# A change to a kernel

A Trainium2 kernel in raw Bass. Each change is traced through the code before it is run; then its result is given, and at the end why.

## The inputs

The reference program's inputs, by name, type and shape:

~~~text
x: float32 [6250, 512]
src: int32 [100000]
dst: int32 [100000]
node_vec1: float32 [6250, 1]
L0_gnn_W1: float32 [512, 8]
L0_gnn_b1: float32 [8]
L0_gnn_gamma: float32 [8]
L0_gnn_beta: float32 [8]
L0_gnn_W2: float32 [8, 512]
L0_gnn_b2: float32 [512]
L0_ffn_w_gate: float32 [1408, 512]
L0_ffn_w_up: float32 [1408, 512]
L0_ffn_w_down: float32 [512, 1408]
L1_gnn_alpha: float32 []
L1_gnn_W: float32 [512, 512]
L1_gnn_b: float32 [512]
L1_ffn_switch_w: float32 [16, 512]
L1_ffn_switch_b: float32 [16]
L1_ffn_expert_w: float32 [16, 512, 512]
L1_ffn_expert_b: float32 [16, 512]
~~~

## The kernel

This version passes the check below. Parts that the changes do not touch are left out, as marked.

~~~python
import concourse.bass as bass
from concourse import mybir
from contextlib import ExitStack
F32 = mybir.dt.float32
F32R = mybir.dt.float32r
BF16 = mybir.dt.bfloat16
F16 = mybir.dt.float16
I32 = mybir.dt.int32
I16 = mybir.dt.int16
U32 = mybir.dt.uint32
ALU = mybir.AluOpType
ACT = mybir.ActivationFunctionType
AX = mybir.AxisListType.X
ds = bass.ds
P = 128
N = 6250
D = 512
DK = D // P
NT = -(-N // P)
LAST = N - (NT - 1) * P
G = 7
E = 100000
EB = 7
EP = 112
C = EB * EP
U = 20
# ... lines 27 to 34 left out
Q = 7
# ... lines 36 to 44 left out
AHEAD = 3
# ... lines 46 to 50 left out
HT = -(-NT // 2)
# ... lines 52 to 56 left out
DX = max(CX, CN * Q)
RING = 4
BY_R = -(-(1 << 16) // RING)
assert all(n * BY_R >> 16 == n // RING for n in range(256))
LANDING = 4
# ... lines 62 to 67 stand in the diff
F = 1408
FB = F // P
NX = 16
CAP = int(1.2 * N / NX)
ET = -(-CAP // P)
XW = D + 4
FIRST = 64
EPS = 1e-5
# ... lines 76 to 78 left out
class Steps:
    def __init__(self, eng, sem):
        self.eng, self.sem, self.n, self.i, self.per = eng, sem, 0, None, 0
    def body(self, i, per, first=0):
# ... lines 83 to 86 left out
    def step(self, ins):
        ins.then_inc(self.sem, 1)
        if self.i is None:
            self.n += 1
            self.eng.wait_ge(self.sem, self.n)
        else:
            self.k += 1
            self.eng.wait_ge(self.sem, self.i * self.per + (self.start + self.k))
def bc(ap, shape):
    return ap.to_broadcast(list(shape))
def wait_alone(eng, sem, value, fence):
    eng.wait_ge(sem, value)
    eng.sem_inc(fence, 1)
def gather_units(nc, pool, table, srcT, msg, landed, msg_ready, first=0):
    def arrived(u):
        pool.wait_ge(landed[u % 2], ((u - first) // 2 + 1) * V * 16)
        pool.sem_inc(msg_ready, V // VS)
    for u in range(first, CV):
        for c in range(u * V, (u + 1) * V):
            nc.gpsimd.indirect_dma_start(msg[:, c, :], None, table,
                                         bass.IndirectOffsetOnAxis(ap=srcT[:, c:c + 1], axis=0)).then_inc(landed[u % 2], 16)
# ... lines 108 to 124 left out
def build_unit(nc, dve, c0, units, units_done, dstT, first, numbers, rel, onehot, msg, rest, mstage, split, related, ready, used, msg_ready):
    with dve.Fori(0, units) as b:
# ... lines 127 to 131 left out
        nc.vector.tensor_copy(hi, msg[:, at, :]).then_inc(split, 1)
# ... lines 133 to 140 left out
        full = (P, U // 2, P, 2)
# ... lines 142 to 152 left out
def build_units_beside(nc, dve, t, ahead, units_done, room, ranges, numbers, rel, pairs, related, ready, used):
    c0, units = range_loaded(nc, dve, ahead)
    dve.reg_mov(room, 1)
    with dve.Fori(0, units):
# ... lines 157 to 159 left out
        full = (P, U // 2, P, 2)
# ... lines 161 to 204 left out
        last = nc.tensor.matmul(acc[j * HX:(j + 1) * HX, :], zerob[:], identb[:], start=False, stop=True)
    return last
GROUPS = ((0, 1, 2, 3), (4, 5, 6))
def groups(loop, part):
    def run(steps, body, g):
        ks = GROUPS[g]
        for step, j in steps:
# ... lines 212 to 215 left out
    first = {(FB - 1, 0.5): [(part.prepare, 0)], (FB - 1, 2): [(part.build, 0)]}
# ... lines 217 to 274 left out
class Part:
    def __init__(self, gate=nothing, up=nothing, low=nothing, down=nothing, prepare=nothing, build=nothing, sums=nothing, layer1=nothing,
                 stats=nothing, scale=nothing, norm=nothing, turn=nothing, residual=nothing, stats_rows=nothing, scale_rows=nothing,
# ... lines 278 to 280 left out
        self.prepare = prepare
        self.build, self.sums, self.layer1 = build, sums, layer1
# ... lines 283 to 289 stand in the diff
            return ctx.enter_context(nc.sbuf_tensor(name, shape, dt))
        def pb(ctx, name, shape, dt):
            return ctx.enter_context(nc.psum_tensor(name, shape, dt))
        stage_sems = []
        def sem(name):
            stage_sems.append(nc.alloc_semaphore(name=name))
            return stage_sems[-1]
# ... lines 297 to 300 left out
        def dram(name, shape, dt):
            return nc.dram_tensor(name, shape, dt, kind="Internal").ap()
# ... lines 303 to 313 left out
        ident = sb(whole, "ident", [P, P], F32)
        identb = sb(whole, "identb", [P, P], BF16)
        iota = sb(whole, "iota", [P, P], F32)
        srcT = sb(whole, "srcT", [P, C], I32)
        dstT = sb(whole, "dstT", [P, DX], I16)
# ... lines 319 to 331 left out
        lanes4 = sb(convs, "lanes4", [P, 4], F32)
        scaling = sb(convs, "scaling", [P, 2], F32)
# ... lines 334 to 354 stand in the diff
            pres = sb(ctx, "pres", [EP, 3, EB, NT], F32)
            cid = sb(ctx, "cid", [EP, 2, EB], F32)
            span = sb(ctx, "span", [EP, 2, NT], F32)
# ... lines 358 to 375 stand in the diff
            top = sb(ctx, "top_a", [P, 2], F32)
            bits = sb(ctx, "bits", [1, 4], I32)
            one = sb(ctx, "one", [1, P], F32)
            lane = sb(ctx, "lane_a", [P, 2], I32)
            HU = 14
            HG = C // (G * HU)
            HB = 4
# ... lines 383 to 416 stand in the diff
                sp.dma_start(extremes.rearrange("m (p b) -> p m b", p=EP), mm[:]).then_inc(s["ext_out"], 16)
                sp.wait_ge(s["ranges"], 1)
                sp.dma_start(lasts, row[0:1, 0, :]).then_inc(s["ext_out"], 16)
                sp.wait_ge(s["lows"], 1)
                sp.dma_start(lo_rows.rearrange("(p c) q -> p (c q)", p=EP), low_b[:]).then_inc(s["ext_out"], 16)
                sp.wait_ge(s["highs"], 1)
                sp.dma_start(hi_rows.rearrange("(p c) q -> p (c q)", p=EP), high_b[:]).then_inc(s["ext_out"], 16)
                sp.wait_ge(s["ext_out"], 64)
                sp.wait_ge(s["hid1"], 1)
                sp.dma_start(hid1_rows.rearrange("(p t) f -> p t f", t=NT), packed[:]).then_inc(s["stored"], 16)
                sp.wait_ge(s["stored"], 16)
# ... lines 428 to 439 stand in the diff
                               allow_small_or_imprecise_dtypes=True)
                nc.gpsimd.iota(cid[:, 1, :], [[-1, EB]], base=1000, channel_multiplier=-EB,
                               allow_small_or_imprecise_dtypes=True)
# ... lines 443 to 450 stand in the diff
                nc.gpsimd.memset(lanes4[:, 2:3], 1.0)
                nc.gpsimd.iota(lanes4[:, 0:1], [[0, 1]], base=0, channel_multiplier=-1, allow_small_or_imprecise_dtypes=True)
                nc.gpsimd.iota(lanes4[:, 3:4], [[0, 1]], base=P, channel_multiplier=1, allow_small_or_imprecise_dtypes=True)
                own.step(nc.gpsimd.memset(outside4[:], 0.0))
                for c in range(4):
                    own.step(nc.gpsimd.affine_select(out=outside4[:, c], in_=outside4[:, c], compare_op=ALU.not_equal, fill=OUTSIDE, base=c * HQ,
                                                     pattern=[[0, H], [1, HT]], channel_multiplier=-1))
                pool.sem_inc(s["lanes"], 1)
# ... lines 459 to 488 stand in the diff
                        dve.wait_ge(s["hist_used"], n - HB + 1)
                    lo_pairs, hi_pairs = (ids_[:, n * HU:(n + 1) * HU].rearrange("p (g j) -> p g j", j=2).unsqueeze(2) for ids_ in (lo_b, hi_b))
                    nc.vector.tensor_tensor(ol[:, n % HB], bc(number2[:].unsqueeze(1), (P, HP, P, 2)), bc(lo_pairs, (P, HP, P, 2)),
                                            ALU.is_equal).then_inc(s["ol"], 1)
# ... lines 493 to 498 stand in the diff
                    own.step(nc.vector.tensor_reduce(mm[:, 1, :], hi_f[:], AX, ALU.max))
                def spans():
                    full = (EP, EB, NT)
                    tiles = bc(iota[0:EP, 0:NT].unsqueeze(1), full)
                    own.step(nc.vector.tensor_tensor(pres[:, 0], bc(mm[:, 0, :].unsqueeze(2), full), tiles, ALU.is_le))
                    own.step(nc.vector.tensor_tensor(pres[:, 1], bc(mm[:, 1, :].unsqueeze(2), full), tiles, ALU.is_ge))
# ... lines 505 to 508 left out
                    dve.sem_inc(s["span"], 1)
                def span_rows():
                    dve.wait_ge(s["span_ps"], 1)
                    nc.vector.tensor_reduce(spanr[:], pL[0][0:2 * NT, 0:EP], AX, ALU.max).then_inc(s["spanr"], 1)
                def tile_ranges():
                    dve.wait_ge(s["row_ps"], 1)
# ... lines 515 to 522 left out
                    own.step(nc.vector.tensor_single_scalar(rowi[0:1, 1, :], rowi[0:1, 0, :], 16, ALU.arith_shift_right))
                    own.step(nc.vector.tensor_copy(r[5], rowi[0:1, 1, :]))
                    own.step(nc.vector.scalar_tensor_tensor(r[4], r[5], float(UNITS), r[2], ALU.mult, ALU.add))
                    own.step(nc.vector.memset(ranges[0:1, NT:NT + 1], UNITS))
# ... lines 527 to 584 stand in the diff
                dve.wait_ge(s["top_ps"], 1)
# ... lines 586 to 595 stand in the diff
                own.step(nc.vector.tensor_tensor(packed[:, :, H:H2], scaled1[:], packed[:, :, 0:H], ALU.subtract))
                dve.sem_inc(s["hid1"], 1)
                fill_table(nc, table1, packed)
                own.step(nc.vector.tensor_scalar_max(invdeg[:], pD[:, 0:NT], 1.0))
                own.step(nc.vector.reciprocal(invdeg[:], invdeg[:]))
# ... lines 601 to 675 stand in the diff
                    n = i * HG + m
                    pe.wait_ge(s["ol"], n + 1)
                    pe.wait_ge(s["oh"], n + 1)
# ... lines 679 to 696 stand in the diff
        ffn = whole.enter_context(ExitStack())
        wgu_hi = sb(ffn, "wgu_hi", [P, 2 * FB, DK, P], F32R)
# ... lines 699 to 703 left out
        s = {n: sem("b_" + n) for n in (
            "numbered ext_in small_in wq signs ps hi lo_done dve msg onehot used agg var std hid2 stored halves "
            "tail picked d_wq d_signs d_ps d_hi d_lo d_out evens odds besides prod reduced far related staged fetched pool tables".split())}
        w_in = sem("b_w_in")
        wd_in = sem("b_wd_in")
        lo_in = [sem(f"b_lo_in{j}") for j in range(LP)]
        hi_in = [sem(f"b_hi_in{j}") for j in range(2)]
        landed = [sem(f"b_landed{h}") for h in range(2)]
        with ExitStack() as ctx:
# ... lines 713 to 716 left out
            var = sb(ctx, "bvar", [P, NT], F32)
            rstd = sb(ctx, "rstd", [P, NT], F32)
            nw = sb(ctx, "bnw", [P, NT], F32)
# ... lines 720 to 728 left out
            numbers = number2[:]
# ... lines 730 to 766 left out
            def _(sp):
# ... lines 768 to 803 left out
                for g in range(M):
# ... lines 805 to 808 left out
                    for back in (0, 5):
                        kind, i = piece_at(g, back)
# ... lines 811 to 830 left out
            def _(dve):
                own = Steps(dve, s["dve"])
                def quantize(size, sign, q, n, signs, done):
                    full = (P, n, P)
                    total, scale, half = (sc[:, j, 0:n] for j in range(3))
# ... lines 836 to 890 left out
                for g in range(M):
# ... lines 892 to 896 left out
                    for back in (5, 3, 0):
                        kind, i = piece_at(g, back)
# ... lines 899 to 916 left out
                lists = ext[0:1].rearrange("a m (u q) -> a m u q", q=Q)
# ... lines 918 to 960 left out
                full = (P, NT, H)
# ... lines 962 to 968 left out
                own.step(nc.vector.tensor_reduce(mean[:], agg[:], AX, ALU.add))
                own.step(nc.vector.tensor_scalar_mul(mean[:], mean[:], 1.0 / H))
                tt(agg[:], agg[:], per_node(mean), ALU.subtract)
# ... lines 972 to 978 stand in the diff
                tt(agg[:], agg[:], gamma_, ALU.mult)
# ... lines 980 to 988 left out
            def _(act):
# ... lines 990 to 1005 left out
                def down(i, m):
# ... lines 1007 to 1010 left out
                    nc.scalar.copy(wdT[:, 0, g, :], pW[:, m % 2, 0:g.stop - g.start, :]).then_inc(s["d_hi"], 1)
                def low(p):
# ... lines 1013 to 1015 left out
                    nc.scalar.activation(far[:], lo8[:, p % LP, :], ACT.Abs, bias=lanes4[:, 0:1]).then_inc(s["far"], 1)
# ... lines 1017 to 1019 left out
                    nc.scalar.activation(los[:, p % LP, 0, :], far[:], ACT.Relu, bias=lanes4[:, 2:3], scale=-1.0).then_inc(s["evens"], 1)
                def high(q):
# ... lines 1022 to 1024 left out
                    nc.scalar.activation(beside[:, q % 2, :], hi4[:, q % 2, :], ACT.Abs, bias=lanes4[:, 1:2]).then_inc(s["besides"], 1)
                def upper_half(q):
                    act.wait_ge(s["reduced"], (q + 1) * MB)
                    nc.scalar.copy(msg[:, q * 4 * MB:(q + 1) * 4 * MB, 0:H], picked[:, q % 2]).then_inc(s["halves"], 1)
# ... lines 1029 to 1035 left out
                for g in range(M):
# ... lines 1037 to 1042 left out
                    for back in (4, 1):
                        kind, i = piece_at(g, back)
# ... lines 1045 to 1067 left out
            def _(pe):
                def products(g):
# ... lines 1070 to 1074 left out
                    for k in range(4):
                        into = pG[g % AHEAD][:, k // 2, k % 2 * H * HT:(k % 2 + 1) * H * HT]
# ... lines 1077 to 1103 left out
                for g in range(M):
                    for back in (4, 1):
                        kind, i = piece_at(g, back)
# ... lines 1107 to 1130 left out
        x_in = [sem(f"c_x_in{k}") for k in range(G)]
# ... lines 1132 to 1134 left out
        with ExitStack() as ctx:
# ... lines 1136 to 1138 left out
            xn = sb(ctx, "xn", [P, 2, D], F32)
            turned = ExitStack()
            xT = [sb(turned, f"xT{g}", [P, 2, DK, len(ks) * P], F32R) for g, ks in enumerate(GROUPS)]
# ... lines 1142 to 1303 left out
                def layer1(i, k, j):
                    T = i * G + k
                    if opens(i, k):
                        wait_alone(pe, s["aggT"], T + 1, s["fence_pe"])
                    elif j == 0:
                        wait_alone(pe, s["aggT"], T + len(GROUPS[int(k >= 4)]), s["fence_pe"])
                    else:
                        wait_alone(pe, s["relu"], T, s["fence_pe"])
                    nc.tensor.matmul(layer_at(i, k), aggT[:, j, :], w2b[:], start=True, stop=True).then_inc(s["conv"], 1)
                def turn(i, k, j):
                    T = i * G + k
                    wait_alone(pe, s["xn"], T + 1, s["fence_pe"])
                    if not opens(i, k):
                        wait_alone(pe, s["xT_lo"], T + 1, s["fence_pe"])
                    into = turn_at(i, k)
                    for c in range(DK):
                        last = nc.tensor.transpose(into[:, c, :], xn[:, j % 2, c * P:(c + 1) * P], ident[:])
                    last.then_inc(s["xT_ps"], 1)
# ... lines 1322 to 1383 left out
                def layer1(i, k, j):
                    T = i * G + k
                    act.wait_ge(s["conv"], T + 1)
                    if j >= 2:
                        act.wait_ge(s["x1"], T - 1)
                    elif not (isinstance(i, int) and i == 0 and k < 4):
                        act.wait_ge(s["row_lo"], T - j - (2 if k < 4 else 3))
                    nc.scalar.activation(xn[:, j % 2, :], layer_at(i, k), ACT.Relu, scale=dinv[:, ds(T, 1)]).then_inc(s["relu"], 1)
# ... lines 1392 to 1395 left out
                def norm(i, k, j):
                    T, g = i * G + k, int(k >= 4)
                    act.wait_ge(s["rs"], i * 2 + (g + 1))
                    if j >= 2:
                        act.wait_ge(s["xT_ps"], T - 1)
                    nc.scalar.activation(xn[:, j % 2, :], xr[:, k, :], ACT.Identity, bias=rs[:, 0, j, 1:2],
                                         scale=rs[:, 0, j, 0:1]).then_inc(s["xn"], 1)
                def turn(i, k, j):
                    T, g = i * G + k, int(k >= 4)
                    act.wait_ge(s["xT_ps"], T + 1)
                    nc.scalar.copy(xT[g][:, 0, :, j * P:(j + 1) * P], turn_at(i, k)).then_inc(s["xT_hi"], 1)
# ... lines 1407 to 1477 left out
                    build_unit(nc, dve, *at_tile.pop(0), units_done, dstT, first_id[:], numbers, rel, pairs, msg, mrest, mstage, s["split"], s["related"], s["onehot"], s["used"], s["msg"])
                    own.step(nc.vector.tensor_scalar_add(first_id[:], first_id[:], float(P)))
                def layer1(i, k, j):
                    T = i * G + k
                    if isinstance(i, int) and i == 0:
                        dve.wait_ge(s["small_in"], SMALL_IN)
                    dve.wait_ge(s["relu"], T + 1)
                    dve.wait_ge(x_in[k], (i + 1) * 16)
                    nc.vector.scalar_tensor_tensor(xr[:, k, :], xn[:, j % 2, :], nv[:, ds(T, 1)], xr[:, k, :],
                                                   ALU.mult, ALU.add).then_inc(s["x1"], 1)
# ... lines 1488 to 1511 left out
                def turn(i, k, j):
                    T, g = i * G + k, int(k >= 4)
                    dve.wait_ge(s["xT_hi"], T + 1)
                    nc.vector.tensor_tensor(xT[g][:, 1, :, j * P:(j + 1) * P], turn_at(i, k),
                                            xT[g][:, 0, :, j * P:(j + 1) * P].bitcast(F32), ALU.subtract).then_inc(s["xT_lo"], 1)
# ... lines 1517 to 1573 left out
        with ExitStack() as ctx:
# ... lines 1575 to 1607 left out
            st = sb(ctx, "dst", [P, G, 6], F32)
# ... lines 1609 to 1615 left out
            top = sb(ctx, "top", [P, G], F32)
# ... lines 1617 to 1619 left out
            base = sb(ctx, "base", [P, G + 1, NX], F32)
# ... lines 1621 to 1777 left out
                def load(i, k):
                    T = i * G + k
                    wait_alone(sp, s["x3"], T + (FREE - 1), s["fence_sp"])
                    sp.dma_start(res[:, third_of(k), :], x2_rows[ds(T * P, P), :]).then_inc(s["loads"], 16)
                    wait_alone(sp, s["loads"], T * 16 + 16, s["loaded"])
# ... lines 1783 to 1891 left out
                def turn(i, k):
                    T = i * G + k
                    wait_alone(pe, s["xf"], T + 1, s["fence_pe"])
                    two = isinstance(i, int) and i == G - 1 and k > 0
                    wait_alone(pe, s["xT"], T + FREE - int(two), s["fence_pe"])
                    into, _ = turned_rows(i, k)
                    for c in range(DK):
                        last = nc.tensor.transpose(into[:, c, :], xf[:, k % 2, c * P:(c + 1) * P], ident[:])
                    last.then_inc(s["xT_ps"], 1)
# ... lines 1901 to 1971 left out
                act.sem_inc(s["cleared"], 1)
# ... lines 1973 to 1993 left out
                def norm(i, k):
                    T = i * G + k
                    act.wait_ge(s["rs"], i + 1)
                    wait_alone(act, s["xT_ps"], T + before(k), s["fence_act"])
                    nc.scalar.activation(xf[:, k % 2, :], agg_at(T), ACT.Identity, bias=scales_at(i)[:, 1, k:k + 1],
                                         scale=scales_at(i)[:, 0, k:k + 1]).then_inc(s["xf"], 1)
                def turn(i, k):
                    T = i * G + k
                    act.wait_ge(s["xT_ps"], T + (1 + FREE))
                    two = isinstance(i, int) and i == G - 1 and k > 0
                    act.wait_ge(s["logits"], T + FREE - int(two))
                    turned, into = turned_rows(i, k)
                    nc.scalar.copy(into, turned[:]).then_inc(s["xT"], 1)
# ... lines 2007 to 2080 left out
            def _(dve):
# ... lines 2082 to 2147 left out
                def stats(i, _):
# ... lines 2149 to 2153 left out
                    dve.sem_inc(s["var"], 1)
                def scales(i, _):
                    wait_alone(dve, s["std"], i + 1, s["fence_dve"])
                    rs = scales_at(i)
                    newton(nc, own, rs[:, 0, :], var[:], nw[:])
                    own.step(nc.vector.scalar_tensor_tensor(rs[:, 1, :], mv[:, :, 0], -1.0, rs[:, 0, :], ALU.mult, ALU.mult))
                    dve.sem_inc(s["rs"], 1)
                full = (P, G, NX)
# ... lines 2162 to 2200 left out
                def place_token(i, _):
                    rs, fin = scales_at(i), finish_at(i)
# ... lines 2203 to 2282 left out
def newton(nc, own, r, v, t):
    own.step(nc.vector.reciprocal(r, r))
    own.step(nc.vector.tensor_mul(t, v, r))
    own.step(nc.vector.tensor_mul(t, t, r))
    own.step(nc.vector.tensor_scalar(t, t, -0.5, 1.5, ALU.mult, ALU.add))
    own.step(nc.vector.tensor_mul(r, r, t))
# ... lines 2289 to 2301 left out
def split3(nc, own, out3, val, rest):
    parts = [out3[:, 0:NT, j * H:(j + 1) * H] for j in range(3)]
    r = [rest[:, j, :].rearrange("p (t f) -> p t f", f=H) for j in range(2)]
    own.step(nc.vector.tensor_copy(parts[0], val[:]))
    own.step(nc.vector.tensor_tensor(r[0], val[:], parts[0], ALU.subtract))
# ... lines 2307 to 2312 stand in the diff
        'L1_ffn_switch_w', 'L1_ffn_switch_b', 'L1_ffn_expert_w', 'L1_ffn_expert_b']
def kernel(**inputs):
    import numpy as np
    import concourse.bacc as bacc
    from concourse.bass_utils import run_bass_kernel_spmd
    nc = bacc.Bacc("TRN2", target_bir_lowering=False, num_devices=1)
# ... lines 2319 to 2329 stand in the diff
    return r.results[0]["out_0"]
~~~

## The check

Each version is built for the chip and then run in the instruction-level simulator with its race detector on. The run must end, and the outputs must be finite and agree with the reference within bounds. A version can fail by a data race, a semaphore race, a deadlock, NaN or inf, wrong values, a read of memory that it has not written, or a refusal by the build. The simulator fills memory that was never written with NaN and refuses most reads of bytes that still belong to an earlier tile.

## Change 1, to the kernel above

~~~diff
--- before.py
+++ after.py
@@ -62,6 +62,7 @@
 FAR = NT * P
 CLEARED = 29
 H = 8
+H1 = H + 1
 H2 = 2 * H
 H3 = 3 * H
 HX = 32
@@ -283,7 +284,7 @@
         self.stats, self.scale, self.norm, self.turn = stats, scale, norm, turn
         self.residual, self.stats_rows, self.scale_rows, self.rows = residual, stats_rows, scale_rows, rows
         self.enter, self.leave = enter, leave
-def program(nc, x, src, dst, node_vec, W1, b1, gamma, beta, W2, b2, w_gate, w_up, w_down,
+def program(nc, x, xT, src, srcs_turned, dst, dsts_turned, node_vec, W1, b1, gamma, beta, W2, b2, w_gate, w_up, w_down,
             alpha, WgT, bg, switch_wT, switch_b, expert_wT, expert_b, out):
     with ExitStack() as whole:
         def sb(ctx, name, shape, dt):
@@ -334,21 +335,21 @@
         number2 = sb(convs, "number2", [P, P, 2], BF16)
         degroot = sb(convs, "degroot", [P, NT], F32)
         s = {n: sem("a_" + n) for n in (
-            "ext_out const cleared src_in dst_in w1_in stats xn xT_ps xT h_ps h_used "
-            "dve lists_f lists_ps lists_used lo_hi ol oh hist_used hist "
-            "span var std degs degs_std span_ps spanr row_ps ranges lows highs numbers pool hid1 stored lanes top top_ps scale scale_ps ".split())}
+            "ext_out const src_in dst_in src_t dst_t w1_in h_ps h_used squared colsum halves "
+            "dve ol oh hist_used hist span var std degs degs_std span_ps spanr row_ps ranges lows highs numbers pool hid1 stored lanes "
+            "top top_ps scale scale_ps ".split())}
         x_in = [[sem(f"a_x_in{j}_{k}") for k in range(G)] for j in range(2)]
+        xT_in = [sem(f"a_xT_in{j}") for j in range(2)]
         with ExitStack() as ctx:
             src_em = sb(ctx, "src_em", [EP, EB * P], I32)
             dst_em = sb(ctx, "dst_em", [EP, EB * P], I32)
-            src_f = sb(ctx, "src_f", [EP, EB * P], F32)
-            dst_f = sb(ctx, "dst_f", [EP, EB * P], F32)
             hi_i = sb(ctx, "hi_i", [EP, EB * P], I32)
-            row_i = sb(ctx, "row_i", [EP, EB * P], I32)
             low_b = sb(ctx, "low_b", [EP, EB * P], BF16)
             high_b = sb(ctx, "high_b", [EP, EB * P], BF16)
             hi_f = sb(ctx, "hi_f", [EP, EB, P], F32)
-            lohi_i = sb(ctx, "lohi_i", [P, 3, C], I32)
+            dst_i = sb(ctx, "dst_i", [P, C], I32)
+            src_i = sb(ctx, "src_i", [P, C], I32)
+            lohi_i = sb(ctx, "lohi_i", [P, 2, C], I32)
             lo_b = sb(ctx, "lo_b", [P, C], BF16)
             hi_b = sb(ctx, "hi_b", [P, C], BF16)
             mm = sb(ctx, "mm", [EP, 2, EB], F32)
@@ -358,18 +359,18 @@
             spanr = sb(ctx, "spanr", [2 * NT, 1], F32)
             row = sb(ctx, "row", [1, 8, NT], F32)
             rowi = sb(ctx, "rowi", [1, 3, NT], I32)
-            w1 = sb(ctx, "w1", [P, DK, H], F32)
+            w1 = sb(ctx, "w1", [P, DK, H1], F32)
+            ones = sb(ctx, "ones", [P, P], F32)
             xt = sb(ctx, "xt", [P, 2, G, D], F32)
-            st = sb(ctx, "st", [P, G, 6], F32)
-            sig = sb(ctx, "sig", [P, 8], F32)
+            xTt = sb(ctx, "xTt", [P, 2, DK, G * P], F32)
+            square = sb(ctx, "square", [P, 2, D], BF16)
+            squares = sb(ctx, "squares", [P, NT], F32)
             zeros = sb(ctx, "azeros", [P, NT], BF16)
-            var = sb(ctx, "var", [P, 2, G], F32)
-            nw = sb(ctx, "nw", [P, G], F32)
+            var = sb(ctx, "var", [P, NT], F32)
+            rstd = sb(ctx, "rstd_a", [P, NT], F32)
             degs = sb(ctx, "degs", [P, NT], F32)
             nwd = sb(ctx, "nwd", [P, NT], F32)
-            mv = sb(ctx, "mv", [P, 2, G, 2], F32)
-            rs = sb(ctx, "rs", [P, 2, G, 2], F32)
-            xT = sb(ctx, "xT", [P, 2, D], F32)
+            hraw = sb(ctx, "hraw", [P, NT, H1], F32)
             h1 = sb(ctx, "h1", [P, NT, H], F32)
             packed = sb(ctx, "packed", [P, NT, H2], F16)
             scaled1 = sb(ctx, "scaled1", [P, NT, H], F32)
@@ -383,34 +384,38 @@
             HP = HU // 2
             ol = sb(ctx, "ol", [P, HB, HP, P, 2], BF16)
             oh = sb(ctx, "oh", [P, HB, HP, NT, 2], BF16)
-            pT = [pb(ctx, f"pT{i}", [P, D], F32) for i in range(2)]
-            pH = pb(ctx, "pH", [P, 512], F32)
+            pH = [pb(ctx, f"pH{i}", [P, 512], F32) for i in range(2)]
             pD = pb(ctx, "pD", [P, 512], F32)
             pL = [pb(ctx, f"pL{i}", [P, 512], F32) for i in range(2)]
-            LISTS = [(lst, b, min(b + 4, EB)) for lst in range(2) for b in (0, 4)]
+            pC = pb(ctx, "pC1", [P, 512], F32)
             block = ctx.enter_context(nc.Block())
             def hidden_at(i):
-                return pH[:, i % 2 * 64:i % 2 * 64 + G * H]
+                return pH[i % 2][:, 0:G * H1]
             @block.sync
             def _(sp):
-                full = (EP - 1) * EB * P
-                EA = 96
-                lists = ((dst, dst_em, "dst_in"), (src, src_em, "src_in"))
-                for lst, em, done in lists:
-                    sp.dma_start(em[0:EA, :], lst[0:EA * EB * P].rearrange("(p c) -> p c", p=EA)).then_inc(s[done], 16)
-                sp.wait_ge(s["cleared"], 2)
-                for lst, em, done in lists:
-                    sp.dma_start(em[EA:EP - 1, :], lst[EA * EB * P:full].rearrange("(p c) -> p c", p=EP - 1 - EA)).then_inc(s[done], 16)
-                    sp.dma_start(em[EP - 1:EP, 0:E - full], lst[full:E].rearrange("(p c) -> p c", p=1)).then_inc(s[done], 16)
+                def load_turned(i):
+                    if i >= 2:
+                        sp.wait_ge(s["h_ps"], (i - 1) * G)
+                    n = min(N - i * G * P, G * P)
+                    sp.dma_start(xTt[:, i % 2, :, 0:n], xT.rearrange("(c p) n -> p c n", p=P)[:, :, i * G * P:i * G * P + n]).then_inc(xT_in[i % 2], 16)
                 def load(i, k):
                     if i >= 2:
-                        sp.wait_ge(s["xT_ps"], (i - 2) * G + k + 1)
+                        sp.wait_ge(s["squared"], (i - 2) * G + k + 1)
                     rows = LAST if i * G + k == NT - 1 else P
                     sp.dma_start(xt[0:rows, i % 2, k, :], x[(i * G + k) * P:(i * G + k) * P + rows, :]).then_inc(x_in[i % 2][k], 16)
+                sp.dma_start(dst_i[:], dsts_turned).then_inc(s["dst_t"], 16)
+                sp.dma_start(dst_em[:], dst.rearrange("(p c) -> p c", p=EP)).then_inc(s["dst_in"], 16)
+                sp.dma_start(w1[:, :, 0:H], W1.rearrange("(k p) h -> p k h", p=P)).then_inc(s["w1_in"], 16)
+                load_turned(0)
+                sp.dma_start(src_i[:], srcs_turned).then_inc(s["src_t"], 16)
+                sp.dma_start(src_em[:], src.rearrange("(p c) -> p c", p=EP)).then_inc(s["src_in"], 16)
                 for k in range(G):
                     load(0, k)
-                sp.dma_start(w1[:], W1.rearrange("(k p) h -> p k h", p=P)).then_inc(s["w1_in"], 16)
-                for i in range(1, G):
+                load_turned(1)
+                for k in range(G):
+                    load(1, k)
+                for i in range(2, G):
+                    load_turned(i)
                     for k in range(G):
                         load(i, k)
                 sp.wait_ge(s["span"], 1)
@@ -428,12 +433,16 @@
             @block.gpsimd
             def _(pool):
                 own = Steps(pool, s["pool"])
+                nc.gpsimd.iota(number2[:], [[1, P], [0, 2]], base=0, channel_multiplier=0,
+                               allow_small_or_imprecise_dtypes=True).then_inc(s["numbers"], 1)
                 own.step(nc.gpsimd.memset(ident[:], 0.0))
                 own.step(nc.gpsimd.affine_select(out=ident[:], in_=ident[:], compare_op=ALU.not_equal, fill=1.0,
                                                  base=0, pattern=[[-1, P]], channel_multiplier=1))
                 nc.gpsimd.tensor_copy(identb[:], ident[:])
+                nc.gpsimd.memset(zeros[:], 0.0)
+                nc.gpsimd.memset(w1[:, :, H:H1], -1.0 / D)
+                nc.gpsimd.memset(ones[:], 1.0).then_inc(s["const"], 1)
                 nc.gpsimd.memset(zerob[:], 0.0)
-                nc.gpsimd.memset(zeros[:], 0.0)
                 nc.gpsimd.iota(iota[:], [[1, P]], base=0, channel_multiplier=0,
                                allow_small_or_imprecise_dtypes=True)
                 nc.gpsimd.iota(cid[:, 0, :], [[1, EB]], base=1, channel_multiplier=EB,
@@ -443,8 +452,6 @@
                 nc.gpsimd.iota(firsts[:], [[-P, NT]], base=0, channel_multiplier=0, allow_small_or_imprecise_dtypes=True)
                 nc.gpsimd.memset(own3[:], 0.0)
                 nc.gpsimd.memset(dstT[:, C:DX], FAR).then_inc(s["const"], 1)
-                nc.gpsimd.iota(number2[:], [[1, P], [0, 2]], base=0, channel_multiplier=0,
-                               allow_small_or_imprecise_dtypes=True).then_inc(s["numbers"], 1)
                 nc.gpsimd.iota(lane[:, 0:1], [[0, 1]], base=0, channel_multiplier=1)
                 nc.gpsimd.memset(one[:], 1.0)
                 nc.gpsimd.memset(table1[:], 0.0)
@@ -459,30 +466,6 @@
             @block.vector
             def _(dve):
                 own = Steps(dve, s["dve"])
-                def statistics(i, ks):
-                    for k in ks:
-                        dve.wait_ge(x_in[i % 2][k], (i // 2 + 1) * 16)
-                        last = nc.vector.bn_stats(st[:, k, :], xt[:, i % 2, k, :])
-                    own.step(last)
-                def variance(i):
-                    if i >= 2:
-                        dve.wait_ge(s["xn"], (i - 1) * G)
-                    for k in range(G):
-                        last = nc.vector.bn_aggr(mv[:, i % 2, k, :], st[:, k, :])
-                    own.step(last)
-                    own.step(nc.vector.tensor_scalar_add(var[:, i % 2], mv[:, i % 2, :, 1], EPS))
-                    dve.sem_inc(s["var"], 1)
-                def scales(i):
-                    dve.wait_ge(s["std"], i + 1)
-                    newton(nc, own, rs[:, i % 2, :, 0], var[:, i % 2], nw[:])
-                    nc.vector.scalar_tensor_tensor(rs[:, i % 2, :, 1], mv[:, i % 2, :, 0], -1.0, rs[:, i % 2, :, 0],
-                                                   ALU.mult, ALU.mult).then_inc(s["stats"], 1)
-                def turned_list(j):
-                    lst, b0, b1 = LISTS[j]
-                    into = (dstT, srcT)[lst][:, 0:C].rearrange("q (p b) -> q b p", b=EB)
-                    dve.wait_ge(s["lists_ps"], j + 1)
-                    nc.vector.tensor_copy(into[:, b0:b1, :], pL[j % 2][:, 0:(b1 - b0) * EP].rearrange("q (b p) -> q b p", p=EP)
-                                          ).then_inc(s["lists_used"], 1)
                 def histogram(i, m):
                     n = i * HG + m
                     if n >= HB:
@@ -493,6 +476,7 @@
                     nc.vector.tensor_tensor(oh[:, n % HB], bc(number2[:, 0:NT].unsqueeze(1), (P, HP, NT, 2)), bc(hi_pairs, (P, HP, NT, 2)),
                                             ALU.is_equal).then_inc(s["oh"], 1)
                 def extreme_tiles():
+                    dve.wait_ge(s["dst_in"], 16)
                     own.step(nc.vector.tensor_single_scalar(hi_i[:], dst_em[:], 7, ALU.arith_shift_right))
                     own.step(nc.vector.tensor_copy(hi_f[:].rearrange("p a b -> p (a b)"), hi_i[:]))
                     own.step(nc.vector.tensor_reduce(mm[:, 0, :], hi_f[:], AX, ALU.min))
@@ -527,58 +511,46 @@
                     own.step(nc.vector.tensor_copy(ranges[0:1, 0:NT], r[4]))
                     dve.sem_inc(s["ranges"], 1)
                 def source_rows():
-                    dve.wait_ge(s["src_in"], 48)
-                    own.step(nc.vector.tensor_single_scalar(hi_i[:], src_em[:], 7, ALU.arith_shift_right))
-                    own.step(nc.vector.tensor_single_scalar(row_i[:], src_em[:], P - 1, ALU.bitwise_and))
-                    nc.vector.scalar_tensor_tensor(src_f[:], row_i[:], float(NT), hi_i[:], ALU.mult, ALU.add).then_inc(s["lists_f"], 1)
+                    dve.wait_ge(s["src_t"], 16)
+                    nc.vector.tensor_single_scalar(lohi_i[:, 0, :], src_i[:], P - 1, ALU.bitwise_and)
+                    own.step(nc.vector.tensor_single_scalar(lohi_i[:, 1, :], src_i[:], 7, ALU.arith_shift_right))
+                    own.step(nc.vector.scalar_tensor_tensor(srcT[:], lohi_i[:, 0, :], float(NT), lohi_i[:, 1, :], ALU.mult, ALU.add))
                 def low_ids():
+                    dve.wait_ge(s["src_in"], 16)
                     own.step(nc.vector.tensor_single_scalar(hi_i[:], src_em[:], 2 * P - 1, ALU.bitwise_and))
                     own.step(nc.vector.tensor_copy(low_b[:], hi_i[:]))
                     dve.sem_inc(s["lows"], 1)
                     own.step(nc.vector.tensor_single_scalar(hi_i[:], src_em[:], 8, ALU.arith_shift_right))
                     own.step(nc.vector.tensor_copy(high_b[:], hi_i[:]))
                     dve.sem_inc(s["highs"], 1)
-                first = {1: extreme_tiles, 2: lambda: turned_list(2), 3: lambda: turned_list(3), 4: spans, 6: span_rows, 7: tile_ranges}
-                nc.vector.memset(dst_em[96:EP, :], FAR).then_inc(s["cleared"], 1)
-                nc.vector.memset(src_em[96:EP, :], 0).then_inc(s["cleared"], 1)
-                dve.wait_ge(s["const"], 1)
-                dve.wait_ge(s["cleared"], 2)
-                dve.wait_ge(s["dst_in"], 48)
-                nc.vector.tensor_copy(dst_f[:], dst_em[:]).then_inc(s["lists_f"], 1)
-                turned_list(0)
-                turned_list(1)
-                dve.wait_ge(s["lists_used"], 2)
-                own.step(nc.vector.tensor_copy(lohi_i[:, 0, :], dstT[:, 0:C]))
-                own.step(nc.vector.tensor_single_scalar(lohi_i[:, 1, :], lohi_i[:, 0, :], P - 1, ALU.bitwise_and))
-                own.step(nc.vector.tensor_single_scalar(lohi_i[:, 2, :], lohi_i[:, 0, :], 7, ALU.arith_shift_right))
-                own.step(nc.vector.tensor_copy(lo_b[:], lohi_i[:, 1, :]))
-                own.step(nc.vector.tensor_copy(hi_b[:], lohi_i[:, 2, :]))
+                def normalized():
+                    full = (P, NT, H)
+                    dve.wait_ge(s["squared"], NT)
+                    own.step(nc.vector.tensor_scalar(var[:], squares[:], 1.0 / D, EPS, ALU.mult, ALU.add))
+                    dve.sem_inc(s["var"], 1)
+                    dve.wait_ge(s["h_used"], G)
+                    dve.wait_ge(s["colsum"], 1)
+                    own.step(nc.vector.tensor_tensor(h1[:], bc(hraw[:, :, H:H1], full), bc(pC[:, 0:H].unsqueeze(1), full), ALU.mult))
+                    own.step(nc.vector.tensor_tensor(h1[:], hraw[:, :, 0:H], h1[:], ALU.add))
+                    dve.wait_ge(s["std"], 1)
+                    newton(nc, own, rstd[:], var[:], nwd[:])
+                    own.step(nc.vector.tensor_tensor(h1[:], h1[:], bc(rstd[:].unsqueeze(2), full), ALU.mult))
+                    nc.vector.tensor_reduce(top[:, 0:1], h1[:].rearrange("p t f -> p (t f)"), AX, ALU.max, apply_absolute_value=True).then_inc(s["top"], 1)
+                first = {1: source_rows, 2: extreme_tiles, 3: spans, 5: span_rows, 6: tile_ranges, 7: low_ids}
+                dve.wait_ge(s["dst_t"], 16)
+                nc.vector.tensor_single_scalar(lohi_i[:, 0, :], dst_i[:], P - 1, ALU.bitwise_and)
+                own.step(nc.vector.tensor_single_scalar(lohi_i[:, 1, :], dst_i[:], 7, ALU.arith_shift_right))
+                nc.vector.tensor_copy(lo_b[:], lohi_i[:, 0, :])
+                own.step(nc.vector.tensor_copy(hi_b[:], lohi_i[:, 1, :]))
                 dve.wait_ge(s["numbers"], 1)
-                dve.sem_inc(s["lo_hi"], 1)
-                statistics(0, range(G))
-                variance(0)
+                dve.wait_ge(s["const"], 2)
                 for i in range(G):
                     for m in range(HG):
                         histogram(i, m)
-                        if i == 0 and m == 0:
-                            scales(0)
-                            source_rows()
                         if i == 0 and m in first:
                             first[m]()
-                        if i == 1 and m == 0:
-                            low_ids()
-                        if i + 1 < G:
-                            if m < 4:
-                                statistics(i + 1, range(2 * m, min(2 * m + 2, G)))
-                            if m == 4:
-                                variance(i + 1)
-                            if m == 6:
-                                scales(i + 1)
-                dve.wait_ge(s["hist"], 1)
-                own.step(nc.vector.tensor_scalar_add(degs[:], pD[:, 0:NT], 1.0))
-                dve.sem_inc(s["degs"], 1)
-                dve.wait_ge(s["h_used"], G)
-                nc.vector.tensor_reduce(top[:, 0:1], h1[:].rearrange("p t f -> p (t f)"), AX, ALU.max, apply_absolute_value=True).then_inc(s["top"], 1)
+                        if i == G - 1 and m == HG - 3:
+                            normalized()
                 dve.wait_ge(s["lanes"], 1)
                 own.step(nc.vector.tensor_single_scalar(lane[:, 1:2], lane[:, 0:1], HQ - 1, ALU.bitwise_and))
                 own.step(nc.vector.tensor_scalar_mul(lanes4[:, 1:2], lane[:, 1:2], -1.0))
@@ -586,10 +558,13 @@
                 own.step(nc.vector.tensor_reduce(top[0:1, 1:2], pL[0][0:1, 0:P], AX, ALU.max))
                 scale_of(nc, own, top[0:1, 1:2].bitcast(I32), bits)
                 dve.sem_inc(s["scale"], 1)
+                dve.wait_ge(s["hist"], 1)
+                own.step(nc.vector.tensor_scalar_add(degs[:], pD[:, 0:NT], 1.0))
+                dve.sem_inc(s["degs"], 1)
+                dve.wait_ge(s["scale_ps"], 1)
+                own.step(nc.vector.tensor_copy(scaling[:], pL[1][:, 0:2]))
                 dve.wait_ge(s["degs_std"], 1)
                 newton(nc, own, dinv[:], degs[:], nwd[:])
-                dve.wait_ge(s["scale_ps"], 1)
-                own.step(nc.vector.tensor_copy(scaling[:], pL[1][:, 0:2]))
                 own.step(nc.vector.tensor_tensor(hid[:], h1[:], bc(dinv[:].unsqueeze(2), (P, NT, H)), ALU.mult))
                 own.step(nc.vector.tensor_scalar(scaled1[:], hid[:], scaling[:, 0:1], None, ALU.mult))
                 own.step(nc.vector.tensor_copy(packed[:, :, 0:H], scaled1[:]))
@@ -601,75 +576,47 @@
                 own.step(nc.vector.tensor_mul(degroot[:], degs[:], dinv[:]))
             @block.scalar
             def _(act):
-                def std(i):
-                    act.wait_ge(s["var"], i + 1)
-                    nc.scalar.activation(rs[:, i % 2, :, 0], var[:, i % 2], ACT.Sqrt).then_inc(s["std"], 1)
-                def norm(i, k):
-                    act.wait_ge(s["stats"], i + 1)
-                    nc.scalar.activation(xt[:, i % 2, k, :], xt[:, i % 2, k, :], ACT.Identity,
-                                         bias=rs[:, i % 2, k, 1:2], scale=rs[:, i % 2, k, 0:1]).then_inc(s["xn"], 1)
-                std(0)
+                act.wait_ge(s["dst_t"], 16)
+                nc.scalar.copy(dstT[:, 0:C], dst_i[:])
                 for i in range(G):
-                    if i == 0:
-                        norm(0, 0)
-                        norm(0, 1)
+                    act.wait_ge(s["h_ps"], i * G + G)
+                    nc.scalar.copy(hraw[:, i * G:(i + 1) * G, :].rearrange("p a b -> p (a b)"), hidden_at(i)).then_inc(s["h_used"], 1)
+                    act.wait_ge(s["h_used"], i + 1)
                     for k in range(G):
                         T = i * G + k
-                        act.wait_ge(s["xT_ps"], T + 1)
+                        act.wait_ge(x_in[i % 2][k], (i // 2 + 1) * 16)
                         if T >= 2:
-                            act.wait_ge(s["h_ps"], T - 1)
-                        nc.scalar.copy(xT[:, T % 2, :], pT[T % 2][:]).then_inc(s["xT"], 1)
-                        if k + 2 < G:
-                            norm(i, k + 2)
-                        elif i + 1 < G:
-                            norm(i + 1, k + 2 - G)
-                        if k == 3 and i + 1 < G:
-                            std(i + 1)
-                    act.wait_ge(s["h_ps"], i * G + G)
-                    nc.scalar.copy(h1[:, i * G:(i + 1) * G, :].rearrange("p a b -> p (a b)"), hidden_at(i)).then_inc(s["h_used"], 1)
+                            act.wait_ge(s["squared"], T - 1)
+                        nc.scalar.activation(square[:, T % 2, :], xt[:, i % 2, k, :], ACT.Square, bias=hraw[:, T, H:H1],
+                                             accum_out=squares[:, T:T + 1]).then_inc(s["squared"], 1)
+                act.wait_ge(s["var"], 1)
+                nc.scalar.activation(rstd[:], var[:], ACT.Sqrt).then_inc(s["std"], 1)
                 act.wait_ge(s["degs"], 1)
                 nc.scalar.activation(dinv[:], degs[:], ACT.Sqrt).then_inc(s["degs_std"], 1)
             @block.tensor
             def _(pe):
                 pe.wait_ge(s["const"], 1)
-                def turn_list(j):
-                    lst, b0, b1 = LISTS[j]
-                    pe.wait_ge(s["lists_f"], lst + 1)
-                    if j >= 2:
-                        pe.wait_ge(s["lists_used"], j - 1)
-                    for b in range(b0, b1):
-                        last = nc.tensor.transpose(pL[j % 2][:, (b - b0) * EP:(b - b0 + 1) * EP],
-                                                   (dst_f, src_f)[lst][:, b * P:(b + 1) * P], ident[0:EP, 0:EP])
-                    last.then_inc(s["lists_ps"], 1)
-                for j in range(4):
-                    turn_list(j) if j < 2 else None
                 nc.tensor.matmul(pD[:, 0:NT], identb[:], zeros[:], start=True, stop=False)
                 def spans():
                     pe.wait_ge(s["span"], 1)
-                    pe.wait_ge(s["lists_used"], 4)
                     nc.tensor.transpose(pL[0][0:2 * NT, 0:EP], span[:].rearrange("p a b -> p (a b)"),
                                         ident[0:EP, 0:EP]).then_inc(s["span_ps"], 1)
                 def span_row():
                     pe.wait_ge(s["spanr"], 1)
                     nc.tensor.transpose(pL[1][0:1, 0:2 * NT], spanr[:], ident[0:2 * NT, 0:2 * NT]).then_inc(s["row_ps"], 1)
-                first = {1: lambda: turn_list(2), 2: lambda: turn_list(3), 4: spans, 6: span_row}
-                def turn(i, k):
-                    T = i * G + k
-                    pe.wait_ge(s["xn"], T + 1)
-                    if T >= 2:
-                        pe.wait_ge(s["xT"], T - 1)
+                def columns():
+                    pe.wait_ge(s["w1_in"], 16)
                     for c in range(DK):
-                        last = nc.tensor.transpose(pT[T % 2][:, c * P:(c + 1) * P], xt[:, i % 2, k, c * P:(c + 1) * P], ident[:])
-                    last.then_inc(s["xT_ps"], 1)
+                        last = nc.tensor.matmul(pC[:, 0:H], ones[:], w1[:, c, 0:H], start=(c == 0), stop=(c == DK - 1))
+                    last.then_inc(s["colsum"], 1)
+                first = {0: columns, 3: spans, 5: span_row}
                 def layer1(i, k):
-                    T = i * G + k
-                    if k == 0 and i >= 2:
-                        pe.wait_ge(s["h_used"], i - 1)
-                    if T == 0:
-                        pe.wait_ge(s["w1_in"], 16)
-                    pe.wait_ge(s["xT"], T + 1)
+                    if k == 0:
+                        pe.wait_ge(xT_in[i % 2], (i // 2 + 1) * 16)
+                        if i >= 2:
+                            pe.wait_ge(s["h_used"], i - 1)
                     for c in range(DK):
-                        last = nc.tensor.matmul(hidden_at(i)[:, k * H:(k + 1) * H], xT[:, T % 2, c * P:(c + 1) * P], w1[:, c, :],
+                        last = nc.tensor.matmul(hidden_at(i)[:, k * H1:(k + 1) * H1], xTt[:, i % 2, c, k * P:(k + 1) * P], w1[:, c, :],
                                                 start=(c == 0), stop=(c == DK - 1))
                     last.then_inc(s["h_ps"], 1)
                 def histogram(i, m):
@@ -679,18 +626,24 @@
                     for c in range(HU):
                         last = nc.tensor.matmul(pD[:, 0:NT], ol[:, n % HB, c // 2, :, c % 2], oh[:, n % HB, c // 2, :, c % 2], start=False, stop=False)
                     last.then_inc(s["hist_used"], 1)
+                def top_row():
+                    pe.wait_ge(s["top"], 1)
+                    nc.tensor.transpose(pL[0][0:1, 0:P], top[:, 0:1], ident[:]).then_inc(s["top_ps"], 1)
                 for i in range(G):
                     for m in range(HG):
+                        if i == G - 1 and m == HG - 1:
+                            top_row()
                         histogram(i, m)
                         if i == 0 and m in first:
                             first[m]()
-                        if m < G:
-                            turn(i, m)
-                        if m > 0:
-                            layer1(i, m - 1)
+                        if i == 0 and 3 <= m < HG - 1:
+                            layer1(0, m - 3)
+                        if i == 0 and m == HG - 1:
+                            for k in range(HG - 4, G):
+                                layer1(0, k)
+                        if i > 0 and m < G:
+                            layer1(i, m)
                 nc.tensor.matmul(pD[:, 0:NT], identb[:], zeros[:], start=False, stop=True).then_inc(s["hist"], 1)
-                pe.wait_ge(s["top"], 1)
-                nc.tensor.transpose(pL[0][0:1, 0:P], top[:, 0:1], ident[:]).then_inc(s["top_ps"], 1)
                 pe.wait_ge(s["lanes"], 1)
                 pe.wait_ge(s["scale"], 1)
                 nc.tensor.matmul(pL[1][:, 0:2], one[:], bits[0:1, 2:4].bitcast(F32), start=True, stop=True).then_inc(s["scale_ps"], 1)
@@ -972,7 +925,7 @@
                 tt(sq, agg[:], agg[:], ALU.mult)
                 own.step(nc.vector.tensor_reduce(var[:], sq, AX, ALU.add))
                 own.step(nc.vector.tensor_scalar(var[:], var[:], 1.0 / H, EPS, ALU.mult, ALU.add))
-                nc.vector.memset(sig[:], 0.0).then_inc(s["var"], 1)
+                dve.sem_inc(s["var"], 1)
                 dve.wait_ge(s["std"], 1)
                 newton(nc, own, rstd[:], var[:], nw[:])
                 tt(agg[:], agg[:], per_node(rstd), ALU.mult)
@@ -2307,6 +2260,7 @@
     own.step(nc.vector.tensor_copy(parts[1], r[0]))
     own.step(nc.vector.tensor_tensor(r[1], r[0], parts[1], ALU.subtract))
     own.step(nc.vector.tensor_copy(parts[2], r[1]))
+FILLED = {'src': 0, 'dst': FAR}
 TURNED = {'L1_gnn_W': (1, 0), 'L1_ffn_switch_w': (1, 0), 'L1_ffn_expert_w': (0, 2, 1)}
 _INS = ['x', 'src', 'dst', 'node_vec1', 'L0_gnn_W1', 'L0_gnn_b1', 'L0_gnn_gamma', 'L0_gnn_beta', 'L0_gnn_W2',
         'L0_gnn_b2', 'L0_ffn_w_gate', 'L0_ffn_w_up', 'L0_ffn_w_down', 'L1_gnn_alpha', 'L1_gnn_W', 'L1_gnn_b',
@@ -2319,11 +2273,19 @@
     arrays, args = {}, []
     for name in _INS:
         a = np.asarray(inputs[name])
+        if name in FILLED:
+            a = np.concatenate([a, np.full(C * P - E, FILLED[name], a.dtype)])
         a = np.ascontiguousarray(np.transpose(a, TURNED[name]) if name in TURNED else a)
         if a.ndim == 0:
             a = a.reshape(1)
-        arrays[f"in_{name}"] = a
-        args.append(nc.dram_tensor(f"in_{name}", a.shape, mybir.dt.from_np(a.dtype), kind="ExternalInput").ap())
+        laid = {f"in_{name}": a}
+        if name == "x":
+            laid["in_x_turned"] = np.ascontiguousarray(a.T)
+        if name in FILLED:
+            laid[f"in_{name}_turned"] = np.ascontiguousarray(a.reshape(C, P).T)
+        for key, b in laid.items():
+            arrays[key] = b
+            args.append(nc.dram_tensor(key, b.shape, mybir.dt.from_np(b.dtype), kind="ExternalInput").ap())
     args.append(nc.dram_tensor("out_0", (N, D), F32, kind="ExternalOutput").ap())
     program(nc, *args)
     r = run_bass_kernel_spmd(nc, [arrays], core_ids=[0])
~~~

### Trace

1. The diff in order.
- Constants: `H1 = H + 1` = 9.
- Signature: `program` takes `xT`, `srcs_turned`, `dsts_turned`.
- Semaphores: `cleared`, `stats`, `xn`, `xT*`, `lists_*`, `lo_hi` go; `src_t`, `dst_t`, `squared`, `colsum`, `halves`, `xT_in[0..1]` come.
- SBUF: `src_f`, `dst_f`, `row_i`, `st`, `sig`, `nw`, `mv`, `rs`, `xT` go; `dst_i`, `src_i`, `ones`, `xTt`, `square`, `squares`, `rstd`, `hraw` come; `lohi_i` has 2 planes; `w1` is 9 wide.
- PSUM: two `pT` banks and one `pH` become two `pH` and `pC`.
- SP: turned loads `load_turned(i)`, and `load(i, k)` gated by `squared`.
- Pool: `number2`, `zeros`, the `w1` column and `ones` move ahead of the first `const`.
- DVE: statistics and list turning go; `normalized()` is called inside the last histogram trip; `source_rows`, `low_ids`, `first` change.
- ACT: copies `dstT`, copies `hraw`, squares with accumulation, one Sqrt.
- PE: no x transposes; `columns`, `layer1` from `xTt`, `top_row` before the last histogram.
- Stage b: the `sig` memset becomes `dve.sem_inc(s["var"], 1)`.
- Host: padded `src`/`dst`, and turned copies.

2. Sizes. C = 7·112 = 784, NT = 49, G = 7, HU = 14, so HG = 784/98 = 8. The histogram index `n = i*HG + m` runs 0..55. Padded lists have 100352 = 112·896 elements, which matches `"(p c) -> p c"` with p = 112. The turned list is [128, 784], the shape of `dst_i`. The shapes agree.

3. PSUM. `pH` 2, `pD` 1, `pL` 2, `pC` 1: six banks, as before. `hidden_at(i)` covers 7·9 = 63 columns of its own bank. Each tile's group runs c = 0..3 to its end before the next tile's `start`, so a later clearing of the bits, which covers the bank's written quadrants on trn2, interrupts no open group. `pD` keeps its long group in another bank. Sound.

4. SBUF growth. `xTt` adds 2·4·896·4 = 28672 bytes, `dst_i` and `src_i` 6272, `square` 2048, `hraw` 1764, `ones` 512; `src_f`, `dst_f`, `row_i` give back 10752, `xT` 4096, one `lohi_i` plane 3136. Net is about +21 KB. The full total cannot be formed, because many allocations are left out.

5. Is `w1` complete before use? Pool writes column 8 before the `const` increment carried by `memset(ones)`. PE waits `const` 1. SP writes columns 0:8 and `columns()` waits `w1_in` 16 at i = 0, m = 0, ahead of `layer1(0, 0)` at m = 3. Both writers are covered.

6. Last tile. LAST = 106 and the turned width for i = 6 is 874. Rows 106..127 of `xt[:, 0, 6]` and columns 874..895 of `xTt[:, 0]` still hold the data of i = 4, which is written and finite. No unwritten bytes are read.

7. Slot reuse. `load_turned(2)` waits `h_ps` 7, after `layer1(0, 6)`. `load(2, k)` waits `squared` k+1, after the square of tile (0, k). `layer1(2, 0)` waits `h_used` 1, after the copy of i = 0 out of `pH[0]`. ACT waits its own `h_used` i+1 before using `hraw[:, T, H:H1]` as bias. `square` slot T%2 waits `squared` T-1. All are matched.

8. First trip, i = 0. DVE: m = 1 `source_rows`, m = 2 `extreme_tiles`, m = 3 `spans`, m = 5 `span_rows`, m = 6 `tile_ranges`, m = 7 `low_ids`. PE: m = 3 `spans` waits `span`, given by DVE at m = 3; m = 5 `span_row` waits `spanr`, given by DVE at m = 5 after `span_ps` from PE m = 3. DVE histogram 4 needs `hist_used` 1, which PE gave at m = 0. PE at m = 7 issues `layer1(0, 4..6)`. The trip ends.

9. Middle trip, i = 3. PE histogram(3, m) waits `ol` 25+m, then `layer1(3, m)` for m = 0..6 waits `xT_in[1]` 32 at m = 0. DVE does nothing but histograms, gated by `hist_used`. ACT follows on `h_ps` 28. It advances.

10. Last trip, i = 6: can DVE enter `normalized()` at m = HG-3 = 5 and leave it? At that point DVE has issued histograms 0..53, so `ol` and `oh` stand at 54 at most. `normalized` first does `dve.wait_ge(s["squared"], NT)`, that is 49.
The squares for T = 42..48 lie behind ACT's `act.wait_ge(s["h_ps"], i * G + G)` = 49 and the copy giving `h_used` 7. So `squared` stops at 42 until `h_ps` is 49.

11. Who gives `h_ps` 49? `layer1(6, 6)`, from `if i > 0 and m < G: layer1(i, m)` at m = 6. In the PE loop `histogram(i, m)` stands before that call. Histogram(6, 6) has n = 54 and waits `pe.wait_ge(s["ol"], n + 1)` = 55. PE's program order therefore puts the wait for 55 before the seventh `layer1`. After `layer1(6, 5)` `h_ps` is 48.

12. Who gives `ol` 55? Only DVE's histogram(6, 6), whose call comes after `normalized()` returns. So DVE waits on `squared` 49, ACT on `h_ps` 49, PE on `ol` 55, and that is DVE's next trip. Could another increment fill `ol`? The printed DVE histogram adds one per n, and PE waits n+1, so no spare count exists. Does the ring depth HB = 4 help? DVE cannot run ahead, because its wait sits in its own stream. The cycle is closed.

13. Remaining places, briefly. `normalized` has one PSUM input in its multiply, `pC`, and SBUF for the other. The formula hraw + (−mean)·colsum, scaled by rstd, is right. `FAR` = 6272 gives low 0 and tile 49, outside 0..48, so padding counts nowhere. In `source_rows`, the earlier reads of `lohi_i` precede an `own.step` on `hi_b`, and VectorE runs as a strict FIFO.

14. Weighing. No earlier race or refusal was found on printed lines. The wait cycle of steps 10 to 12 involves no timing: every schedule reaches `normalized()` with `ol` at 54. The forecast is a hang near the end of stage a, with DVE, ACT and PE stuck on one another.

Verdict before the run: it deadlocks (chance of passing: 3 in 100).

### Result

The version deadlocked.

~~~text
DeadlockException: Deadlock detected!
simulate(): machine quiescent with 7 timeline(s) still parked — deadlock:
  Core 0: DVE waits for ACT, ACT waits for PE, PE waits for DVE.
  The program has branches, so an instruction said to be still to come may never run.
  Core 0: DVE is stuck at I-449 (TensorScalarPtr, kernel.py:529): a_squared (Sem109) is 42 and must be >= 49. ACT I-684 (Activation, kernel.py:590) would add 1, but comes 2 instructions after I-680, where ACT is stuck; 6 more instructions would add to it.
  Core 0: ACT is stuck at I-680 (TensorCopy, kernel.py:583): a_h_ps (Sem107) is 48 and must be >= 49. PE I-1807 (Matmult, kernel.py:619) would add 1, but comes 18 instructions after I-1789, where PE is stuck.
  Core 0: PE is stuck at I-1789 (EventSemaphore, just before kernel.py:627): a_ol (Sem113) is 54 and must be >= 55. DVE I-473 (TensorTensor, kernel.py:474) would add 1, but comes 13 instructions after I-449, where DVE is stuck; 1 more instruction would add to it.
  Core 0: SP is stuck at I-163 (DMACopy, kernel.py:431): a_hid1 (Sem130) is 0 and must be >= 1. DVE I-522 (EventSemaphore, just before kernel.py:2253) would add 1, but comes 40 instructions after I-449, where DVE is stuck.
  Core 0: PL is stuck at I-1844 (EventSemaphore, just before kernel.py:299): barrier_Pool_Activation_PE_DVE_SP_gather (Sem96) is 0 and must be >= 4. PE I-1837 (Drain, just after kernel.py:649) would add 1, but comes 39 instructions after I-1789, where PE is stuck; 27 more instructions would add to it.
~~~

## Trying a fix

Steps 10 to 12 found it: DVE I-449 is the `squared` 42 of 49, ACT I-680 the `h_ps` 48 of 49, and PE I-1789 the `ol` 54 of 55. `normalized()` must follow histogram(6, 6), while still preceding the `top` that PE awaits before histogram(6, 7).

~~~diff
--- before.py
+++ after.py
@@ -550,5 +550,5 @@
                         if i == 0 and m in first:
                             first[m]()
-                        if i == G - 1 and m == HG - 3:
+                        if i == G - 1 and m == HG - 2:
                             normalized()
                 dve.wait_ge(s["lanes"], 1)
~~~

With `ol` and `oh` at 55, PE passes histogram(6, 6) and issues `layer1(6, 6)`; `h_ps` reaches 49, ACT finishes its squares and Sqrt, and `top` releases `top_row`. DVE's histogram 55 needs only `hist_used` 52, given earlier. Space is unchanged. The untested remainder carries the risk: the rewritten normalization's values, the later semaphore order and the left-out stages. The printed formula, padding and waits agree, so a pass is likely. Chance of passing: 85 in 100.

The patched version passed the check.

The pass confirms that DVE, ACT and PE now get through the last trip and that the check accepts the rest; the patched version was not run on a chip. The patch cures the fault and leaves one histogram instead of two behind `normalized()`. "must follow histogram(6, 6)" is too strong: with DVE unchanged, PE could issue `layer1(6, 6)` ahead of `histogram(6, 6)`.

## Why change 1 failed

The rule follows from the code: each engine meets its waits in program order, so an increment that a wait needs may not stand behind a wait on work that the waiting engine issues later. Before the change, DVE waited for `h_used` G and produced `top` after the whole loop, and PE waited for `top` after its own loop, so no histogram stood behind either wait.

A chip would hang too, since no timing enters (not run); the Trainium skill's page on debugging hangs lists unsatisfiable semaphore waits as a cause.

The trace in hindsight. Steps 10 to 12 decided it and hold: they derived from the code the three counts at which the engines stopped. Recounted: HG = 8, n = 54 for `histogram(6, 6)`, six PSUM banks before and after, and net SBUF growth near 21 KB. Step 4 left the SBUF total open because allocations are left out; the simulation was reached, so space was not refused. Steps 3, 5, 6, 7 and 13 found no fault; the patched version keeps those lines and passes the check.

To carry over. When a block that waits for another engine's work is placed inside an interleaved loop, write each engine's waits and increments in program order around it and check that no increment it needs, directly or through further engines, stands behind a wait on what the blocked engine issues afterwards.
